# A change to a kernel

A Trainium2 kernel in raw Bass. Each change is traced through the code before it is run; then its result is given, and at the end why.

## The inputs

From the reference program:

~~~python
kernel_name = 'mk_gnn_resnorm_d2_gnn_r8_3687d6'
~~~

The reference program's inputs, by name, type and shape:

~~~text
x: float32 [12500, 64]
src: int32 [200000]
dst: int32 [200000]
edge_attr_64: float32 [200000, 64]
edge_weight: float32 [200000]
L1_gnn_WQ: float32 [64, 64]
L1_gnn_bQ: float32 [64]
L1_gnn_WK: float32 [64, 64]
L1_gnn_bK: float32 [64]
L1_gnn_WE: float32 [64, 64]
L1_gnn_bE: float32 [64]
L1_gnn_WV: float32 [64, 64]
L1_gnn_bV: float32 [64]
~~~

## The kernel

This version passes the check below. Parts that the changes do not touch are left out, as marked.

~~~python
import math
from contextlib import ExitStack
import concourse.bass as bass
from concourse import mybir
F32 = mybir.dt.float32
BF16 = mybir.dt.bfloat16
I32 = mybir.dt.int32
U32 = mybir.dt.uint32
ALU = mybir.AluOpType
ACT = mybir.ActivationFunctionType
AX = mybir.AxisListType.X
P = 128
# ... lines 13 to 17 left out
GE = GT * P
# ... lines 19 to 21 left out
NB = 10
ROUND = 12582912.0
TILES = 1568
PAIRS = TILES // 2
RUN = 8
DENSE_TILES = 1088
DENSE_COLS = 6144
SUM_TILES = 140
# ... lines 30 to 36 stand in the diff
ROWS = 6
DENSE_ITERS = 78
# ... lines 39 to 47 stand in the diff
LN_BLOCKS = 14
KVQ_BLOCKS = 7
EDGE_BUFS = 6
KV_BUFS = 4
BASE_TURNS = 24
PUT_BUFS = 3
ARENA = 30720
QUART = 32
SPAN = P // QUART + 1
class Chain:
    def __init__(self, eng, sem, base=0):
        self.eng, self.sem, self.base, self.n = eng, sem, base, 0
    def __call__(self, ins):
        self.n += 1
        ins.then_inc(self.sem, 1)
        self.eng.wait_ge(self.sem, self.base + self.n)
def general(nc, ctx, sem, x, src, dst, edge_attr, edge_weight, WQ, bQ, WK, bK, WE, bE, WV, bV, out):
    N, D = x.shape
    E = src.shape[0]
    DH = D // HEADS
    NJ = -(-N // P // (2 * NB)) * 2 * NB
# ... lines 69 to 71 left out
    NT = P * NJ
# ... lines 73 to 75 left out
    EP = NCH * CE
    NQ = EP // GE
    QB = -(-NQ // P)
# ... lines 79 to 88 left out
    edge_rows = nc.dram_tensor("edge_rows", [EP + P, D], F32).ap()
# ... lines 90 to 101 left out
    x_sb = sb("x_sb", [P, NJ * D])
    u_sb = sb("u_sb", [P, NJ * D])
# ... lines 104 to 126 left out
    ones = sb("ones", [P, NJ])
# ... lines 128 to 133 left out
    first = sb("first", [P, 1])
# ... lines 135 to 142 left out
    prev_nat, dst_f, prev_f = nat_f[:, 0].bitcast(I32), nat_f[:, 1], nat_f[:, 2]
    src_f = sums[:, :, :].rearrange("p a e -> p (a e)")[:, 0:QB * GE].rearrange("p (r i) -> p r i", i=GE)
# ... lines 145 to 148 left out
    src_hi, src_lo, dst_hi, dst_lo = (digits[:, a] for a in range(4))
    HOT = 2 * P + 3 * NJ
    HB = 4
# ... lines 152 to 190 left out
    class EdgeSems:
        def __init__(self, name, parts):
            def one(what):
                return sem(f"{what}_{name}")
            def pair(what):
                return [sem(f"{what}_{name}{b}") for b in range(2)]
# ... lines 197 to 213 left out
    S_ATT = EdgeSems("att", 1)
# ... lines 215 to 249 left out
    def run_sp(sp):
        sp.wait_ge(cleared, 1)
        for a, nat in ((src, src_nat), (dst, dst_nat), (edge_weight, w_nat)):
            full = (QB - 1) * P
            sp.dma_start(nat[:, 0:QB - 1, :], a[0:full * GE].rearrange("(r p i) -> p r i", p=P, i=GE)).then_inc(loaded_e, 16)
            sp.dma_start(nat[0:QF - full, QB - 1, :], a[full * GE:QF * GE].rearrange("(p i) -> p i", i=GE)).then_inc(loaded_e, 16)
            sp.dma_start(nat[QF - full:QF - full + 1, QB - 1, 0:REST], a[QF * GE:E].rearrange("(p i) -> p i", p=1)).then_inc(loaded_e, 16)
# ... lines 257 to 259 left out
        sp.dma_start(prev_nat[:, 1:QB - 1, :], dst[P * GE - 1:full * GE - 1].rearrange("(r p i) -> p r i", p=P, i=GE)).then_inc(loaded_e, 16)
        sp.dma_start(prev_nat[0:QF - full, QB - 1, :], dst[full * GE - 1:QF * GE - 1].rearrange("(p i) -> p i", i=GE)).then_inc(loaded_e, 16)
        sp.dma_start(prev_nat[QF - full:QF - full + 1, QB - 1, 0:REST], dst[QF * GE - 1:E - 1].rearrange("(p i) -> p i", p=1)).then_inc(loaded_e, 16)
# ... lines 263 to 270 left out
        sp.dma_start(same_rows[0:full * GE].rearrange("(r p i) -> p r i", p=P, i=GE), same_nat[:, 0:QB - 1, :]).then_inc(same_stored, 16)
        sp.dma_start(same_rows[full * GE:NQ * GE].rearrange("(p i) -> p i", i=GE), same_nat[0:NQ - full, QB - 1, :]).then_inc(same_stored, 16)
# ... lines 273 to 275 left out
        def zero_ends(S, F):
            rows, half = edge_rows, P // 2
            end = rows.shape[0] - P
            for b in range(2):
                sp.dma_start(rows[end + b * half:end + (b + 1) * half, :], zeros[0:half, 0:D]).then_inc(S.rows_stored[b], 16)
        def load_same(S, b, at):
            rows = P if S is S_ATT else D
# ... lines 283 to 412 left out
    def run_act(act):
# ... lines 414 to 420 left out
        size = (EP + NT) * D // (4 * P)
# ... lines 422 to 495 left out
    def run_dve(dve):
        v = nc.vector
        link = Chain(dve, vec_pre)
# ... lines 499 to 512 left out
        for a, to in ((0, src_pf), (1, dst_pf), (2, w_p[:, 0:NT_TILES])):
            to_v = to.rearrange("p (q u) -> p u q", u=GT)
            for r in range(QB):
                rows = min(P, NQ - r * P)
# ... lines 517 to 730 left out
    def run_pe(pe):
# ... lines 732 to 742 left out
        for nat in (src_f, dst_f, w_nat):
            for r in range(QB):
                rows = min(P, NQ - r * P)
# ... lines 746 to 846 left out
def window_starts(E, N, top):
    runs, low = [], 0
    for s in range(0, PAIRS, RUN):
        at = (s + RUN / 2) * 2 * P / E
        slope = round(2 * N * at * 2 * P / E)
        first = round(N * at * at - P / 2 - slope * (RUN - 1) / 2)
# ... lines 853 to 859 left out
        low = first + slope * (RUN - 1) if n == RUN else top
    return runs
def pieces(lo, hi, size):
    at = lo
# ... lines 864 to 867 left out
def fast(nc, ctx, sem, run_sem, flag, flag_ready, x, src, dst, edge_attr, edge_weight, WQ, bQ, WK, bK, WE, bE, WV, bV, out):
    N, D = x.shape
# ... lines 870 to 872 left out
    NB = -(-N // P)
    NT = NB * P
    LAST = N - (NB - 1) * P
    NQ = TILES // 4
    QB = -(-NQ // P)
# ... lines 878 to 881 left out
    RUNS = window_starts(E, N, NT - P)
    BASE = [first + slope * r for _, n, first, slope in RUNS for r in range(n)]
    assert len(BASE) == PAIRS and all(a <= b <= a + P for a, b in zip(BASE, BASE[1:])) and BASE[-1] + P >= NT
    assert BASE[DENSE_TILES // 2 - 1] + P <= DENSE_COLS
    GROUPS = -(-DENSE_COLS // GROUP)
    WIDTH = [min(GROUP, DENSE_COLS - g * GROUP) for g in range(GROUPS)]
# ... lines 888 to 891 left out
    SPILL_ROWS = SPILL * P
    GROUP_NODES = [HALF if g else NT for g in range(GROUPS)]
    GROUP_ROW = [TRASH_ROWS + sum(GROUP_NODES[:g]) + g * SPILL_ROWS for g in range(GROUPS)]
    DENSE_ROWS = GROUP_ROW[-1] + GROUP_NODES[-1] + SPILL_ROWS
    FOLD_TILES = DENSE_TILES - SUM_TILES
    assert TRASH_ROWS * GROUP >= DENSE_TILES * P and sum(n for n, near in CHUNKS[:SUM_CHUNKS]) * STREAMS == SUM_TILES
    assert BASE[(SUM_TILES - 1) // 2] + P <= GROUP
    DENSE_BLOCKS = DENSE_COLS // P
# ... lines 900 to 913 left out
    x_sb = sb("x_sb", [P, NB * D])
    u_sb = sb("u_sb", [P, NB * D])
    src_idx = sb("src_idx", [P, TILES], I32)
    w_tab = sb("w_tab", [P, TILES])
    rel = sb("rel", [P, TILES])
    ident = sb("ident", [P, P])
    halves = sb("halves", [P, D])
    iota_f = sb("iota_f", [P, P])
    prior = sb("prior", [P, 2 * P])
    earlier = prior[:, P:2 * P]
    blank = sb("blank", [P, GROUP])
    ones = sb("ones", [P, P])
    spare = sb("spare", [P, STREAMS])
# ... lines 927 to 932 left out
    bad = sb("bad", [P, 7])
    bad_all = sb("bad_all", [1, 4])
# ... lines 935 to 938 left out
    arena = sb("arena", [P, ARENA])
    banks = ctx.enter_context(nc.psum_tensor("banks", [P, 8, 512], F32))
# ... lines 941 to 953 left out
    carve = Carver()
    base = carve(TILES)
    src_f = carve(TILES)
    dst_f = carve(TILES)
# ... lines 958 to 964 stand in the diff
    dst_step = carve(TILES)
    key = carve(DENSE_TILES)
    dense_idx = carve(DENSE_TILES, dt=I32)
    add_idx = carve(DENSE_TILES, dt=I32)
    add_w = carve(DENSE_TILES)
    repeats = carve(STREAMS)
    keep = carve(STREAMS, dt=I32)
# ... lines 972 to 978 stand in the diff
    quarters = carve(QUART)
    deg_sums = junk.rearrange("p s e -> p (s e)")[:, 0:4 * NB]
    same_before = carve(FOLD_TILES)
    trash = carve(FOLD_TILES)
    nth_tile = carve(FOLD_TILES)
    fold_keep = carve(STREAMS, LOAD_ROUNDS[1], dt=I32)
    fold_else = carve(STREAMS, LOAD_ROUNDS[1], dt=I32)
    spill_top = carve(8)
    spill_no = carve(8)
    spill_count = carve(2)
    spill_slot = carve(SPILL, 8)
    spill_at = carve(8, 3)
    spill_list = carve(SPILL, 3)
    spill_edge = carve(SPILL, dt=I32)
    spill_dst = carve(SPILL, dt=I32)
    spill_w = carve(SPILL)
    spill_row = carve(SPILL, 2)
# ... lines 996 to 1005 stand in the diff
    src_nf, dst_nf, key_nf = nat_f[:, 0], nat_f[:, 1], nat_f[:, 2]
    low_ni = nat_f[:, 0].bitcast(I32)
    carve = Carver()
# ... lines 1009 to 1019 left out
    carve = Carver()
# ... lines 1021 to 1036 left out
    carve.at = edges_end
    x1T = carve(2, KVQ_BLOCKS * P)
    kvq = carve(2, KVQ_BLOCKS, 3 * D)
    pads_set, consts, nat_loaded, w_loaded = sem("pads_set"), sem("consts"), sem("nat_loaded"), sem("w_loaded")
# ... lines 1041 to 1047 stand in the diff
    spill_hots = sem("spill_hots")
    spill_listed = sem("spill_listed")
    spill_named = sem("spill_named")
    spill_fetched = sem("spill_fetched")
    spill_ready = sem("spill_ready")
    spill_written = sem("spill_written")
    spill_vec = sem("spill_vec")
    spill_gathered = run_sem("spill_gathered")
    planes_act = run_sem("planes_act")
    planes_dve = run_sem("planes_dve")
# ... lines 1058 to 1064 stand in the diff
    rows_loaded = [sem("rows_loaded0"), sem("rows_loaded1")]
    rows_done = sem("rows_done")
    summed = sem("summed")
    adds_ready = sem("adds_ready")
    added = [sem(f"added{s}") for s in range(STREAMS)]
# ... lines 1070 to 1142 left out
    WIN, OFF = windows(DENSE_TILES // 2, ITERS, TPI // 2)
    DONE = finished(WIN, FIRST_BLOCK)
    LOOPS = ITERS + 1
    DUE = [[] for _ in range(LOOPS)]
    DUE_UPTO = [0] * LOOPS
    for i, blocks in enumerate(DONE):
        at = i + 2 if i < ITERS - 3 else ITERS - 1 if i < ITERS - 1 else ITERS
# ... lines 1150 to 1154 left out
    A_WIN, A_OFF = windows(0, ATT, 4)
# ... lines 1156 to 1184 left out
    assert all(sum(1 for m in z if ITEMS[m][0] == "pair") <= PLANES for z in ITEMS_IN)
# ... lines 1186 to 1211 left out
        at = GROUP_ROW[g] + (GROUP_NODES[g] if kind == "spill" else 0) + j * P
        return dense_v[at:at + P, :]
    UPDATES = []
    for i in range(LOOPS):
        late = [b for b in DUE[i] if b >= DENSE_BLOCKS]
# ... lines 1217 to 1220 left out
    assert max(GROUP_AT) < LOOPS
    UPDATED_AT = {}
    for n, (kind, i, what) in enumerate(UPDATES):
        for b in (what if kind == "tail" else GROUP_BLOCKS[what]):
# ... lines 1225 to 1237 stand in the diff
    LOAD_OF = [(n, i) for n, (c, first, m) in enumerate(LOADS) for i in range(m)]
    HOT_BATCHES = TILES // HB
    ADDS_READY, ready = [], 0
    for n, (c, i, m) in enumerate(LOADS):
        ADDS_READY += [ready + 1] * m if c >= SUM_CHUNKS else [ready + 1 + z for z in range(m)]
        ready = ADDS_READY[-1]
# ... lines 1244 to 1251 stand in the diff
        at, rows = GROUP_ROW[g], GROUP_NODES[g] + SPILL_ROWS
        return sp.dma_start(dense_v[at:at + rows, c0:c1].rearrange("(j p) c -> p j c", p=P), blank[:, c0:c1].unsqueeze(1).broadcast_to([P, rows // P, c1 - c0]))
    def setup_sp(sp):
        sp.wait_ge(pads_set, 1)
        for a, nat in ((dst, dst_nat), (src, src_nat), (edge_weight, w_nat)):
            done = w_loaded if a is edge_weight else nat_loaded
            sp.dma_start(nat[:, 0:QB - 1, :], a[0:FULL * GE].rearrange("(r p i) -> p r i", p=P, i=GE)).then_inc(done, 16)
            sp.dma_start(nat[0:QF - FULL, QB - 1, :], a[FULL * GE:QF * GE].rearrange("(p i) -> p i", i=GE)).then_inc(done, 16)
# ... lines 1260 to 1269 stand in the diff
            sp.dma_start(to, of.rearrange("(p f) -> p f", p=1)).then_inc(tables, 16)
        sp.wait_ge(tail_cleared, 1)
        sp.wait_ge(rows_done, ROUNDS)
        sp.dma_start(x_sb[:, 0:(NB - 1) * D].rearrange("p (j f) -> p j f", f=D), x[0:(NB - 1) * P, :].rearrange("(j p) f -> p j f", p=P)).then_inc(x_loaded, 16)
        sp.dma_start(x_sb[0:LAST, (NB - 1) * D:NB * D], x[(NB - 1) * P:N, :]).then_inc(x_loaded, 16)
# ... lines 1275 to 1277 left out
        for a in range(8):
            sp.dma_start(e_bias[:, a, :], bE.partition_broadcast(P)).then_inc(tables, 16)
    def run_sp(sp):
# ... lines 1281 to 1301 left out
        for a in range(ATT):
# ... lines 1303 to 1316 left out
            sp.dma_start(att_buf(a)[:, 0:upto], dst[t0:t0 + upto].partition_broadcast(P)).then_inc(win_loaded[n], 16)
        n_y = 0
        for c in range(NB // LN_BLOCKS):
# ... lines 1320 to 1322 left out
            sp.dma_start(out[j0 * P:whole * P, :].rearrange("(j p) f -> p j f", p=P), u_sb[:, j0 * D:whole * D].rearrange("p (j f) -> p j f", f=D)).then_inc(y_stored, 16)
            n_y += 1
            if whole < j1:
                sp.dma_start(out[whole * P:N, :], u_sb[0:LAST, whole * D:NB * D]).then_inc(y_stored, 16)
                n_y += 1
        sp.wait_ge(y_stored, 16 * n_y)
    def setup_pool(pool):
# ... lines 1330 to 1334 left out
        pool.memset(ones[:, :], 1.0).then_inc(consts, 1)
        pool.wait_ge(consts, 1)
        pool.affine_select(out=ident[:, :], in_=ident[:, :], compare_op=ALU.not_equal, fill=1.0, base=0, pattern=[[-1, P]], channel_multiplier=1)
        pool.affine_select(out=earlier, in_=earlier, compare_op=ALU.is_gt, fill=0.0, base=0, pattern=[[-1, P]], channel_multiplier=1).then_inc(consts, 1)
        pool.iota(trash, pattern=[[P, FOLD_TILES]], base=SUM_TILES * P, channel_multiplier=1, allow_small_or_imprecise_dtypes=True)
        pool.iota(nth_tile, pattern=[[1, FOLD_TILES]], base=1, channel_multiplier=0, allow_small_or_imprecise_dtypes=True)
        pool.iota(spill_no, pattern=[[1, 8]], base=1, channel_multiplier=0, allow_small_or_imprecise_dtypes=True)
# ... lines 1342 to 1344 left out
        for at, n, first, slope in RUNS:
# ... lines 1346 to 1349 left out
        pool.wait_ge(consts, 4)
        pool.affine_select(out=halves[:, :], in_=halves[:, :], compare_op=ALU.not_equal, fill=1.0, base=-D, pattern=[[-1, D]], channel_multiplier=1).then_inc(consts, 1)
        gp = nc.gpsimd
        for r in range(ROUNDS):
# ... lines 1354 to 1363 stand in the diff
            if r == ROUNDS - FETCH_AT:
                pool.wait_ge(spill_named, 1)
                for of, to in ((src, spill_src), (dst, spill_dst), (edge_weight, spill_w)):
                    for b in range(SPILL):
                        gp.indirect_dma_start(out=to[:, b:b + 1], out_offset=None, in_=of.rearrange("(e o) -> e o", o=1),
                                             in_offset=bass.IndirectOffsetOnAxis(ap=spill_edge[:, b:b + 1].bitcast(U32), axis=0)).then_inc(spill_fetched, 16)
            pool.wait_ge(adds_ready, ADDS_READY[r])
            for s, t in enumerate(round_tiles(r)):
                if i and not folded:
                    pool.wait_ge(added[s], 16 * r)
                if not CHUNKS[c][1]:
                    gp.indirect_dma_start(out=dense, out_offset=bass.IndirectOffsetOnAxis(ap=add_idx[:, t:t + 1].bitcast(U32), axis=0),
                                         in_=add_w[:, t:t + 1], in_offset=None, compute_op=ALU.add).then_inc(added[s], 16)
                else:
                    idx = add_idx if folded else dense_idx
                    gp.indirect_dma_start(out=dense, out_offset=bass.IndirectOffsetOnAxis(ap=idx[:, t:t + 1].bitcast(U32), axis=0),
                                         in_=add_w[:, t:t + 1], in_offset=None).then_inc(added[s], 16)
# ... lines 1381 to 1404 left out
        for at, n, first, slope in RUNS:
# ... lines 1406 to 1416 left out
    def setup_act(act):
        act.wait_ge(key_made, 1)
        act.dma_start(key_rows[0:FULL * GE].rearrange("(r p i) -> p r i", p=P, i=GE), key_nf[:, 0:QB - 1, :]).then_inc(key_stored, 16)
        act.wait_ge(key_stored, 16)
        act.wait_ge(nat_copied, 12)
        def load_rows(n):
            c, i, m = LOADS[n]
            size, near = CHUNKS[c]
# ... lines 1425 to 1431 stand in the diff
        for rnd in range(ROUNDS):
# ... lines 1433 to 1440 stand in the diff
                if n >= 2:
                    act.wait_ge(hots_used, n - 1)
                for t in range(HB):
                    col = n * HB + t
# ... lines 1445 to 1450 left out
        act.dma_start(node_rows[0].rearrange("(j p) f -> p j f", p=P), u_sb[:, :].rearrange("p (j f) -> p j f", f=D)).then_inc(node_first, 16)
# ... lines 1452 to 1532 left out
        at = P + 8 * BASE_TURNS + a % 2 * 8 * HEADS
# ... lines 1534 to 1538 left out
    def setup_dve(dve):
        v = nc.vector
        link = Chain(dve, pre)
        for nat in (dst_nat, src_nat):
            v.memset(nat[:, QB - 1, :], 0)
        v.memset(w_nat[:, QB - 1, :], 0.0).then_inc(pads_set, 1)
# ... lines 1545 to 1548 left out
        def copy_turned(n, to):
            to_v = to.rearrange("p (q u) -> p u q", u=4)
            for r in range(QB):
                rows = min(P, NQ - r * P)
                m = n * QB + r
                dve.wait_ge(nat_turned, m + 1)
                v.tensor_copy(to_v[:, :, r * P:r * P + rows], banks[:, m % 4, :].rearrange("p (u q) -> p u q", u=4)[:, :, 0:rows]).then_inc(nat_copied, 1)
# ... lines 1556 to 1578 left out
        link(v.tensor_scalar(src_hi[:, d], src_hi[:, d], float(DENSE_ROWS - 1), None, ALU.min))
        link(v.tensor_copy(dense_idx, src_hi[:, d]))
        link(v.tensor_scalar(dense_idx, dense_idx, GROUP.bit_length() - 1, None, ALU.logical_shift_left))
        link(v.tensor_scalar(tmp_i[:, d], dst_i[:, d], GROUP - 1, None, ALU.bitwise_and))
# ... lines 1583 to 1620 stand in the diff
            link(v.tensor_scalar(tmp_i, src_idx[:, :], 7, None, ALU.logical_shift_right))
            link(v.tensor_copy(src_hi, tmp_i))
        def dst_digits():
# ... lines 1624 to 1636 stand in the diff
            dve.wait_ge(consts, 5)
            v.tensor_tensor(quarters, halves[:, 0:QUART], halves[:, QUART:2 * QUART], ALU.add).then_inc(quarters_set, 1)
        iota_ps = banks[:, 7, 0:P]
        prior_ps = banks[:, 7, P:3 * P]
# ... lines 1641 to 1643 left out
        def hots(n):
            if n >= 2:
                dve.wait_ge(hots_used, n - 1)
            at = slice(n * HB, (n + 1) * HB)
            def is_digit(to, digit, size):
                return v.tensor_tensor(to, iota_ps[:, 0:size].unsqueeze(1).broadcast_to([P, HB, size]), digit[:, at].unsqueeze(2).broadcast_to([P, HB, size]), ALU.is_equal)
            is_digit(hot_hi[:, n % 2, :, 0:NB], src_hi, NB)
# ... lines 1651 to 1656 stand in the diff
            load, at = LOAD_OF[rnd]
            if at == 0:
# ... lines 1659 to 1665 stand in the diff
                    v.scalar_tensor_tensor(junk[:, s, 0:P], keys[:, s, e], key[:, t:t + 1], weights[:, s, e], ALU.is_equal, ALU.mult, accum_out=add_w[:, t:t + 1])
                    last = v.scalar_tensor_tensor(junk[:, s, P:2 * P], keys[:, s, e], key[:, t:t + 1], earlier_ps, ALU.is_equal, ALU.mult, accum_out=repeats[:, s:s + 1])
                last.then_inc(rows_done, 1)
                dve.wait_ge(rows_done, rnd + 1)
                vec = Chain(dve, summed, rnd * 3)
                v.tensor_scalar(keep, repeats, 0.0, -1.0, ALU.is_gt, ALU.add)
                vec(v.scalar_tensor_tensor(elsewhere, repeats, 0.0, spare[:, :], ALU.is_gt, ALU.mult))
                cols = slice(CHUNK_AT[c], CHUNK_AT[c] + size * STREAMS)
                idx = add_idx[:, cols].rearrange("p (s i) -> p s i", s=STREAMS)[:, :, i]
                vec(v.tensor_tensor(idx, dense_idx[:, cols].rearrange("p (s i) -> p s i", s=STREAMS)[:, :, i], keep, ALU.bitwise_and))
                vec(v.tensor_tensor(idx, idx, elsewhere, ALU.bitwise_or))
            elif c >= SUM_CHUNKS:
# ... lines 1678 to 1681 left out
                dve.wait_ge(rows_done, rnd + 1)
# ... lines 1683 to 1691 left out
            else:
# ... lines 1693 to 1698 left out
                dve.wait_ge(rows_done, rnd + 1)
            if rnd + 1 == ROUNDS or ADDS_READY[rnd + 1] > ADDS_READY[rnd]:
                dve.sem_inc(adds_ready, 1)
            if rnd == 0:
# ... lines 1703 to 1761 stand in the diff
        fin(v.tensor_scalar(deg[:, 1, :], banks[:, 6, P:P + NB], 1.0, None, ALU.add))
        v.tensor_scalar(inv_out[:, :], deg[:, 0, :], 0.0, None, ALU.is_gt)
        fin(v.tensor_scalar(inv_in9[:, :], deg[:, 1, :], 0.0, 1.0 - ALPHA, ALU.is_gt, ALU.mult))
# ... lines 1765 to 1779 left out
        dve.wait_ge(spill_fetched, 16 * 3 * SPILL)
# ... lines 1781 to 1784 left out
        late(v.scalar_tensor_tensor(spill_row[:, :, 1], spill_row[:, :, 1], float(HALF + SPILL_ROWS), spill_base, ALU.mult, ALU.add))
        late(v.tensor_scalar(spill_row[:, :, 1], spill_row[:, :, 1], float(DENSE_ROWS - 1), None, ALU.min))
        late(v.tensor_copy(spill_idx, spill_row[:, :, 1]))
        late(v.tensor_scalar(spill_idx, spill_idx, GROUP.bit_length() - 1, None, ALU.logical_shift_left))
# ... lines 1789 to 1796 stand in the diff
        dve.wait_ge(node_first, 16)
        v.tensor_scalar(flag[:, :], bad_all[:, 3:4], 0.0, None, ALU.is_gt).then_inc(flag_ready, 1)
    def run_dve(dve):
        v = nc.vector
        iota_ps = banks[:, 7, 0:P]
# ... lines 1802 to 1808 left out
        def add_window(k, i):
            n = k * ITERS + i
            win = banks[:, 5 + (k * LOOPS + i) % 2, :]
            first, size = WIN[i]
# ... lines 1813 to 1845 left out
        for k in range(STEPS):
            if k == STEPS - 1:
                v.memset(out_scale[:, :], 1.0)
            for i in range(LOOPS):
# ... lines 1850 to 1855 left out
                if done:
                    dve.wait_ge(turned, DUE_STAGES * k + sum(1 for z in DUE[:i + 1] if z))
                    parts = banks[:, 3 + (k * LOOPS + i) % 2, 0:256].rearrange("p (j f) -> p j f", f=D)
                    late = [b for b in done if b < DENSE_BLOCKS]
# ... lines 1860 to 1912 left out
        def picks(a):
# ... lines 1914 to 1924 left out
            v.tensor_tensor(pick[:, a % 2, :].rearrange("p (r e) -> p r e", r=4), att_buf(a).rearrange("p (r e) -> p r e", r=4), base_ps.unsqueeze(2).broadcast_to([P, 4, 2 * P]), ALU.is_equal).then_inc(pick_made, 1)
            v.tensor_tensor(put[:, a % PUT_BUFS, :, :], iota_ps.unsqueeze(1).broadcast_to([P, 8, P]), rel[:, t].unsqueeze(2).broadcast_to([P, 8, P]), ALU.is_equal).then_inc(pick_made, 1)
# ... lines 1927 to 1936 left out
        def add_messages(a):
            win = banks[:, 5 + a % 2, :]
            first, size = A_WIN[a]
# ... lines 1940 to 1980 left out
    def setup_pe(pe):
# ... lines 1982 to 1984 left out
        for nat in (dst_nf, src_nf, w_nat):
            if nat is w_nat:
                pe.wait_ge(w_loaded, 16 * 3)
            for r in range(QB):
                rows = min(P, NQ - r * P)
                if n >= 4:
                    pe.wait_ge(nat_copied, n - 3)
                for u in range(4):
                    last = nc.tensor.transpose(banks[:, n % 4, u * P:u * P + rows], nat[0:rows, r, u * P:(u + 1) * P], ident[0:rows, 0:rows])
                last.then_inc(nat_turned, 1)
                n += 1
        pe.wait_ge(bad_counted, 1)
        nc.tensor.matmul(banks[0:1, 6, 0:1], bad[:, 6:7], ones[:, 0:1], start=True, stop=True).then_inc(bad_summed, 1)
        mm = nc.tensor.matmul
        pe.wait_ge(consts, 5)
        mm(banks[:, 4, 0:NB], blank[:, 0:P], blank[:, 0:NB], start=True, stop=False, skip_group_check=True)
# ... lines 2001 to 2012 stand in the diff
            last.then_inc(hots_used, 1)
        pe.wait_ge(quarters_set, 1)
        pe.wait_ge(deg_copied, 1)
        for r in range(4):
# ... lines 2017 to 2030 stand in the diff
        def node_ready(k, b):
            if k == 0:
                if not asked[0]:
# ... lines 2034 to 2045 left out
        def item(k, m):
# ... lines 2047 to 2064 left out
            else:
                pe.wait_ge(spill_gathered, 16 * SPILL * (k + 1))
# ... lines 2067 to 2167 left out
def build(nc, x, src, dst, edge_attr, edge_weight, WQ, bQ, WK, bK, WE, bE, WV, bV, out):
    args = (x, src, dst, edge_attr, edge_weight, WQ, bQ, WK, bK, WE, bE, WV, bV, out)
    with ExitStack() as ctx:
        def sem(name):
            return ctx.enter_context(nc.semaphore(name))
# ... lines 2173 to 2186 left out
        def _(sp):
# ... lines 2188 to 2194 left out
        def _(pool):
# ... lines 2196 to 2202 left out
        def _(act):
# ... lines 2204 to 2210 left out
        def _(dve):
# ... lines 2212 to 2218 left out
        def _(pe):
# ... lines 2220 to 2246 left out
~~~

## The check

Each version is built for the chip and then run in the instruction-level simulator with its race detector on. The run must end, and the outputs must be finite and agree with the reference within bounds. A version can fail by a data race, a semaphore race, a deadlock, NaN or inf, wrong values, a read of memory that it has not written, or a refusal by the build. The simulator fills memory that was never written with NaN and refuses most reads of bytes that still belong to an earlier tile.

## Change 1, to the kernel above

~~~diff
--- before.py
+++ after.py
@@ -30,7 +30,6 @@
 TRASH_ROWS = 136
 SPILL = 2
 GROUP = 1024
-FIRST_COLS = 128
 TPI = 6
 SLOTS = 7
 PLANES = 4
@@ -39,9 +38,10 @@
 RAW_SPAN = 0.92
 AGG = 16 * P
 STREAMS = 4
-CHUNKS = [(19, 0), (16, 2), (36, 1), (36, 1), (33, 1), (33, 1), (33, 1), (33, 1), (33, 1)]
+CHUNKS = [(19, 0), (16, 2), (36, 1), (36, 1), (36, 1), (36, 1), (33, 1), (15, 1), (14, 1), (13, 1), (11, 1), (7, 1)]
 SUM_CHUNKS = 2
-FETCH_AT = 8
+FETCH_AT = 12
+HOT_FROM = 3
 LOAD_ROUNDS = (5, 5, 3)
 HB = 8
 FAR = 17
@@ -958,7 +958,7 @@
     dst_i = carve(TILES, dt=I32)
     tmp_i = carve(TILES, dt=I32)
     ROW = max(n + 2 * near for near, n in enumerate(LOAD_ROUNDS)) * P
-    assert 2 * STREAMS * ROW <= carve.at and STREAMS * ROW + STREAMS * LOAD_ROUNDS[0] * P <= (NB - 1) * D
+    assert 2 * STREAMS * ROW <= carve.at and STREAMS * ROW <= 2 * QB * GE and 3 * QB * GE <= (NB - 1) * D
     src_lo = carve(TILES)
     src_hi = carve(TILES)
     dst_lo = carve(TILES)
@@ -972,7 +972,6 @@
     elsewhere = carve(STREAMS, dt=I32)
     junk = carve(STREAMS, 5 * P)
     hot_lo = carve(2, HB, P)
-    hot_at = carve.at
     hot_hi = carve(2, HB, NB + SPAN)
     hot_hw = carve(2, HB, NB + SPAN)
     hot_dst = carve(2, HB, QUART)
@@ -996,10 +995,10 @@
     spill_idx = carve(SPILL, dt=I32)
     spill_low = carve(SPILL, dt=I32)
     spill_base = carve(SPILL)
-    spill_hot = hot_lo.rearrange("p a t e -> p (a t e)")[:, 0:8 * P].rearrange("p (i e) -> p i e", e=P), arena[:, hot_at:hot_at + 8 * P].rearrange("p (i e) -> p i e", e=P)
-    FIRST_ROW = LOAD_ROUNDS[0] * P
-    row_at = [(u_sb, 0, ROW), (x_sb, 0, ROW)], [(arena, 0, ROW), (arena, STREAMS * ROW, ROW)], [(u_sb, STREAMS * ROW, FIRST_ROW), (x_sb, STREAMS * ROW, FIRST_ROW)]
-    rows_at = [[z[:, at:at + STREAMS * size].rearrange("p (s e) -> p s e", s=STREAMS) for z, at, size in kinds] for kinds in row_at]
+    spill_hot = [u_sb[:, at:at + 8 * P].rearrange("p (i e) -> p i e", e=P) for at in range(STREAMS * ROW, STREAMS * ROW + SPILL * 8 * P, 8 * P)]
+    assert STREAMS * ROW + SPILL * 8 * P <= NB * D
+    row_at = [(u_sb, 0), (arena, 0)], [(x_sb, 0), (arena, STREAMS * ROW)]
+    row_in = [[z[:, at:at + STREAMS * ROW].rearrange("p (s e) -> p s e", s=STREAMS) for z, at in kinds] for kinds in row_at]
     nat_i = u_sb[:, 0:3 * QB * GE].rearrange("p (a r i) -> p a r i", a=3, i=GE)
     src_nat, dst_nat, w_nat = nat_i[:, 0].bitcast(I32), nat_i[:, 1].bitcast(I32), nat_i[:, 2]
     nat_f = x_sb[:, 0:3 * QB * GE].rearrange("p (a r i) -> p a r i", a=3, i=GE)
@@ -1041,7 +1040,7 @@
     nat_floats, nat_turned, nat_copied = sem("nat_floats"), sem("nat_turned"), sem("nat_copied")
     bad_counted, bad_summed, pre, blank_set = sem("bad_counted"), sem("bad_summed"), sem("pre"), sem("blank_set")
     first_cleared = sem("first_cleared")
-    dense_cleared = [sem(f"dense_cleared{g}") for g in range(GROUPS)]
+    dense_cleared = [[sem(f"dense_cleared{g}_{h}") for h in range(2 if g else 1)] for g in range(GROUPS)]
     fold_vec = sem("fold_vec")
     spill_counted = sem("spill_counted")
     spill_based = sem("spill_based")
@@ -1058,7 +1057,7 @@
     pair_used = run_sem("pair_used")
     tables = sem("tables")
     key_made = sem("key_made")
-    digits_made = sem("digits_made")
+    checks_made = sem("checks_made")
     key_stored = sem("key_stored")
     tail_cleared = sem("tail_cleared")
     x_loaded = sem("x_loaded")
@@ -1225,13 +1224,14 @@
             UPDATED_AT[b] = n
     assert len(UPDATED_AT) == NB
     ROUNDS = DENSE_TILES // STREAMS
-    ROUND_OF = [(c, i) for c, (n, near) in enumerate(CHUNKS) for i in range(n)]
+    CHUNK_ORDER = list(range(len(CHUNKS) - 1, SUM_CHUNKS - 1, -1)) + list(range(SUM_CHUNKS))
+    ROUND_OF = [(c, i) for c in CHUNK_ORDER for i in range(CHUNKS[c][0])]
+    FOLD_ROUNDS = sum(n for n, near in CHUNKS[SUM_CHUNKS:])
     CHUNK_AT = [STREAMS * sum(n for n, near in CHUNKS[:c]) for c in range(len(CHUNKS))]
     assert len(ROUND_OF) == ROUNDS and all(n >= FAR + 2 for n, near in CHUNKS if not near)
-    LOADS = [(c, i, min(LOAD_ROUNDS[near], n - i)) for c, (n, near) in enumerate(CHUNKS) for i in range(0, n, LOAD_ROUNDS[near])]
-    row_in = [rows_at[2 if n % 2 and c == 0 else n % 2] for n, (c, i, m) in enumerate(LOADS)]
-    assert CHUNKS[0][1] == 0 and all(near for n, near in CHUNKS[1:])
-    FIRST_ARENA = min(n for n, z in enumerate(row_in) if z is rows_at[1])
+    LOADS = [(c, i, min(LOAD_ROUNDS[CHUNKS[c][1]], CHUNKS[c][0] - i)) for c in CHUNK_ORDER for i in range(0, CHUNKS[c][0], LOAD_ROUNDS[CHUNKS[c][1]])]
+    assert all(near == 1 for n, near in CHUNKS[SUM_CHUNKS:]) and STREAMS * FOLD_ROUNDS == FOLD_TILES
+    FIRST_SUM = min(n for n, (c, i, m) in enumerate(LOADS) if c < SUM_CHUNKS)
     LOADED = [0] * len(LOADS)
     for n, (c, i, m) in enumerate(LOADS):
         LOADED[n] = (16 if c >= SUM_CHUNKS else 32) + (LOADED[n - 2] if n >= 2 else 0)
@@ -1244,8 +1244,10 @@
     def round_tiles(r):
         c, i = ROUND_OF[r]
         return [CHUNK_AT[c] + s * CHUNKS[c][0] + i for s in range(STREAMS)]
+    PLACE_AT, NAME_AT = FOLD_ROUNDS + 4, FOLD_ROUNDS + 9
+    PACE = [3 if c == 0 else 2 for c, i in ROUND_OF]
     def hots_upto(rnd):
-        return max(0, rnd + 1 - CHUNKS[0][0]) * HOT_BATCHES // (ROUNDS - CHUNKS[0][0])
+        return sum(PACE[HOT_FROM:rnd + 1]) * HOT_BATCHES // sum(PACE[HOT_FROM:])
     def att_buf(a):
         return dst_end if a == ATT - 1 else dst_in[:, a % EDGE_BUFS, :]
     def clear(sp, g, c0, c1):
@@ -1260,10 +1262,13 @@
             sp.dma_start(nat[QF - FULL:QF - FULL + 1, QB - 1, 0:REST], a[QF * GE:E].rearrange("(p i) -> p i", p=1)).then_inc(done, 16)
         sp.wait_ge(blank_set, 1)
         sp.dma_start(dense_v[0:1, :], blank[0:1, :]).then_inc(first_cleared, 16)
-        clear(sp, 0, 0, FIRST_COLS).then_inc(first_cleared, 16)
-        sp.wait_ge(rows_loaded[0], 32)
-        for g in range(GROUPS):
-            clear(sp, g, 0 if g else FIRST_COLS, WIDTH[g]).then_inc(dense_cleared[g], 16)
+        clear(sp, GROUPS - 1, GROUP // 2, GROUP).then_inc(dense_cleared[GROUPS - 1][1], 16)
+        sp.wait_ge(rows_loaded[0], 16)
+        clear(sp, GROUPS - 1, 0, GROUP // 2).then_inc(dense_cleared[GROUPS - 1][0], 16)
+        for g in range(GROUPS - 2, 0, -1):
+            clear(sp, g, GROUP // 2, GROUP).then_inc(dense_cleared[g][1], 16)
+            clear(sp, g, 0, GROUP // 2).then_inc(dense_cleared[g][0], 16)
+        clear(sp, 0, 0, GROUP).then_inc(dense_cleared[0][0], 16)
         for to, of in ((w_kvq[0:D, 0:D], WK), (w_kvq[0:D, D:2 * D], WV), (w_kvq[0:D, 2 * D:3 * D], WQ)):
             sp.dma_start(to, of).then_inc(tables, 16)
         for to, of in ((w_kvq[D:D + 1, 0:D], bK), (w_kvq[D:D + 1, D:2 * D], bV), (w_kvq[D:D + 1, 2 * D:3 * D], bQ)):
@@ -1354,10 +1359,13 @@
             c, i = ROUND_OF[r]
             folded = c >= SUM_CHUNKS
             if i == 0:
-                top = BASE[(CHUNK_AT[c] + CHUNKS[c][0] * STREAMS) // 2 - 1] + P - 1
-                pool.wait_ge(first_cleared, 32)
-                for g in range(top // GROUP + 1 if top >= FIRST_COLS else 0):
-                    pool.wait_ge(dense_cleared[g], 16)
+                low = BASE[CHUNK_AT[c] // 2]
+                top = BASE[(CHUNK_AT[c] + CHUNKS[c][0] * STREAMS - 1) // 2] + P - 1
+                pool.wait_ge(first_cleared, 16)
+                for g in range(low // GROUP, top // GROUP + 1):
+                    for h, z in enumerate(dense_cleared[g]):
+                        if not g or low < g * GROUP + (h + 1) * GROUP // 2 and top >= g * GROUP + h * GROUP // 2:
+                            pool.wait_ge(z, 16)
                 if r and not folded:
                     for s in range(STREAMS):
                         pool.wait_ge(added[s], 16 * r)
@@ -1425,7 +1433,7 @@
             at = (CHUNK_AT[c] + i - near) * P
             for a, of in enumerate((key_rows,) if c >= SUM_CHUNKS else (key_rows, edge_weight)):
                 rows = of[at:at + size * STREAMS * P].rearrange("(s e) -> s e", s=STREAMS)[:, 0:(m + 2 * near) * P]
-                act.dma_start(row_in[n][a][:, :, 0:(m + 2 * near) * P], rows.partition_broadcast(P)).then_inc(rows_loaded[n % 2], 16)
+                act.dma_start(row_in[n % 2][a][:, :, 0:(m + 2 * near) * P], rows.partition_broadcast(P)).then_inc(rows_loaded[n % 2], 16)
         load_rows(0)
         load_rows(1)
         n = 0
@@ -1433,8 +1441,8 @@
             load, at = LOAD_OF[rnd]
             if at == LOADS[load][2] - 1 and load + 2 < len(LOADS):
                 act.wait_ge(rows_done, rnd + 1)
-                if load + 2 == FIRST_ARENA:
-                    act.wait_ge(digits_made, 1)
+                if load + 2 == FIRST_SUM:
+                    act.wait_ge(checks_made, 1)
                 load_rows(load + 2)
             while n < hots_upto(rnd):
                 act.wait_ge(hots_made, n + 1)
@@ -1583,38 +1591,38 @@
         link(v.tensor_tensor(dense_idx, dense_idx, tmp_i[:, d], ALU.bitwise_or))
         link(v.tensor_copy(src_hi[:, d], tmp_i[:, d]))
         link(v.scalar_tensor_tensor(key, key, float(GROUP), src_hi[:, d], ALU.mult, ALU.add))
+        z = slice(SUM_TILES, DENSE_TILES)
+        link(v.tensor_scalar(dst_lo[:, z], dst_lo[:, z], -2.0, 1.0, ALU.mult, ALU.add))
+        link(v.tensor_tensor(add_w[:, z], dst_lo[:, z], w_tab[:, z], ALU.mult))
         dve.wait_ge(consts, 3)
         half, edge = E // P, E % P
-        def signs():
-            z = slice(SUM_TILES, DENSE_TILES)
-            link(v.tensor_scalar(dst_lo[:, z], dst_lo[:, z], -2.0, 1.0, ALU.mult, ALU.add))
-            link(v.tensor_tensor(add_w[:, z], dst_lo[:, z], w_tab[:, z], ALU.mult))
         def count_outside():
             v.memset(bad[:, :], 0.0)
             link(v.tensor_tensor(rel[:, :], dst_f, base, ALU.subtract))
             v.memset(rel[:, half + 1:TILES], 0.0)
             link(v.memset(rel[edge:P, half:half + 1], 0.0))
-            link(v.tensor_scalar(src_lo, rel[:, :], 0.0, None, ALU.is_lt))
-            link(v.tensor_reduce(bad[:, 0:1], src_lo, AX, ALU.add))
+            link(v.tensor_scalar(src_f, rel[:, :], 0.0, None, ALU.is_lt))
+            link(v.tensor_reduce(bad[:, 0:1], src_f, AX, ALU.add))
         def count_beyond():
-            link(v.tensor_scalar(src_hi, rel[:, :], float(P - 1), None, ALU.is_gt))
-            link(v.tensor_reduce(bad[:, 1:2], src_hi, AX, ALU.add))
+            link(v.tensor_scalar(src_f, rel[:, :], float(P - 1), None, ALU.is_gt))
+            link(v.tensor_reduce(bad[:, 1:2], src_f, AX, ALU.add))
             v.memset(rel[:, half + 1:TILES], -1.0)
             link(v.memset(rel[edge:P, half:half + 1], -1.0))
         def count_far():
             far = DENSE_TILES - FAR
-            link(v.tensor_tensor(dst_lo[:, 0:far], dst_f[:, 0:far], dst_f[:, FAR:DENSE_TILES], ALU.is_equal))
-            link(v.tensor_reduce(bad[:, 2:3], dst_lo[:, 0:far], AX, ALU.add))
+            link(v.tensor_tensor(src_f[:, 0:far], dst_f[:, 0:far], dst_f[:, FAR:DENSE_TILES], ALU.is_equal))
+            link(v.tensor_reduce(bad[:, 2:3], src_f[:, 0:far], AX, ALU.add))
         def count_near(reach):
             first = CHUNK_AT[[near for n, near in CHUNKS].index(reach)] - reach
             size = (CHUNK_AT + [DENSE_TILES])[max(c for c, (n, near) in enumerate(CHUNKS) if near == reach) + 1] - first
-            link(v.tensor_tensor(dst_lo[:, 0:size], dst_f[:, first:first + size], dst_f[:, first + reach:first + size + reach], ALU.is_equal))
-            link(v.tensor_reduce(bad[:, 2 + reach:3 + reach], dst_lo[:, 0:size], AX, ALU.add))
+            link(v.tensor_tensor(src_f[:, 0:size], dst_f[:, first:first + size], dst_f[:, first + reach:first + size + reach], ALU.is_equal))
+            link(v.tensor_reduce(bad[:, 2 + reach:3 + reach], src_f[:, 0:size], AX, ALU.add))
         def count_negative():
-            link(v.tensor_scalar(src_lo, w_tab[:, :], 0.0, None, ALU.is_lt))
-            link(v.tensor_reduce(bad[:, 5:6], src_lo, AX, ALU.add))
+            link(v.tensor_scalar(src_f, w_tab[:, :], 0.0, None, ALU.is_lt))
+            link(v.tensor_reduce(bad[:, 5:6], src_f, AX, ALU.add))
             link(v.tensor_reduce(bad[:, 6:7], bad[:, 0:6], AX, ALU.add))
             dve.sem_inc(bad_counted, 1)
+            dve.sem_inc(checks_made, 1)
         def src_digits():
             link(v.tensor_scalar(tmp_i, src_idx[:, :], P - 1, None, ALU.bitwise_and))
             link(v.tensor_copy(src_lo, tmp_i))
@@ -1624,13 +1632,12 @@
             link(v.tensor_scalar(tmp_i, dst_i, QUART - 1, None, ALU.bitwise_and))
             link(v.tensor_copy(dst_lo, tmp_i))
             link(v.tensor_scalar(tmp_i, dst_i, QUART.bit_length() - 1, None, ALU.logical_shift_right))
-            link(v.tensor_copy(dst_f, tmp_i))
+            link(v.tensor_copy(src_f, tmp_i))
         def dst_steps():
             link(v.tensor_copy(dst_i, base))
             link(v.tensor_scalar(dst_i, dst_i, QUART.bit_length() - 1, None, ALU.logical_shift_right))
-            link(v.tensor_copy(src_f, dst_i))
-            link(v.tensor_tensor(dst_step, dst_f, src_f, ALU.subtract))
-            dve.sem_inc(digits_made, 1)
+            link(v.tensor_copy(dst_step, dst_i))
+            link(v.tensor_tensor(dst_step, src_f, dst_step, ALU.subtract))
         def read_bad():
             dve.wait_ge(bad_summed, 1)
             v.tensor_copy(bad_all[:, 0:1], banks[0:1, 6, 0:1])
@@ -1651,6 +1658,35 @@
             is_digit(hot_hi[:, n % 2, :, NB:NB + SPAN], dst_step, SPAN)
             is_digit(hot_lo[:, n % 2], src_lo, P)
             is_digit(hot_dst[:, n % 2], dst_lo, QUART).then_inc(hots_made, 1)
+        late = Chain(dve, spill_vec)
+        def count_spill():
+            late(v.scalar_tensor_tensor(nth_tile, same_before, 0.0, nth_tile, ALU.is_gt, ALU.mult))
+            v.max(spill_top, nth_tile)
+            late(v.tensor_scalar(same_before, same_before, 0.0, None, ALU.is_gt))
+            late(v.tensor_reduce(spill_count[:, 0:1], same_before, AX, ALU.add))
+            late(v.tensor_scalar(spill_count[:, 1:2], spill_count[:, 0:1], 8.0, None, ALU.is_gt))
+            dve.sem_inc(spill_counted, 1)
+        def place_spill():
+            dve.wait_ge(spill_based, 1)
+            v.tensor_scalar(bad_all[:, 1:2], banks[0:1, 6, 8:9], float(SPILL_ROWS), None, ALU.is_gt)
+            v.tensor_copy(bad_all[:, 2:3], banks[0:1, 6, 9:10])
+            v.tensor_scalar(spill_at[:, :, 2], spill_top, 0.0, None, ALU.is_gt)
+            v.tensor_scalar(spill_at[:, :, 0], spill_top, float(SUM_TILES - 1), None, ALU.add)
+            v.tensor_copy(spill_at[:, :, 1], spare[:, 0:1].broadcast_to([P, 8]))
+            late(v.tensor_tensor(spill_no, spill_no, banks[:, 6, 0:1].broadcast_to([P, 8]), ALU.add))
+            late(v.tensor_tensor(spill_no, spill_no, spill_at[:, :, 2], ALU.mult))
+            for b in range(SPILL):
+                late(v.tensor_scalar(spill_slot[:, b, :], spill_no, -1.0 - b * P, None, ALU.add))
+            late(v.tensor_reduce(bad_all[:, 3:4], bad_all[:, 0:3], AX, ALU.add))
+            for b in range(SPILL):
+                late(v.tensor_tensor(spill_hot[b], iota_ps.unsqueeze(1).broadcast_to([P, 8, P]), spill_slot[:, b, :].unsqueeze(2).broadcast_to([P, 8, P]), ALU.is_equal))
+            dve.sem_inc(spill_hots, 1)
+        def name_spill():
+            dve.wait_ge(spill_listed, 1)
+            late(v.tensor_copy(spill_list, banks[:, 6, 16:16 + 4 * SPILL].rearrange("p (b c) -> p b c", b=SPILL)[:, :, 0:3]))
+            late(v.scalar_tensor_tensor(spill_row[:, :, 0], spill_list[:, :, 0], float(P), spill_list[:, :, 1], ALU.mult, ALU.add))
+            late(v.tensor_copy(spill_edge, spill_row[:, :, 0]))
+            dve.sem_inc(spill_named, 1)
         fold = Chain(dve, fold_vec)
         made = 0
         for rnd in range(ROUNDS):
@@ -1659,7 +1695,7 @@
                 dve.wait_ge(rows_loaded[load % 2], LOADED[load])
             c, i = ROUND_OF[rnd]
             size, near = CHUNKS[c]
-            keys, weights = row_in[load]
+            keys, weights = row_in[load % 2]
             if not near:
                 e = slice(at * P, (at + 1) * P)
                 for s, t in enumerate(round_tiles(rnd)):
@@ -1703,59 +1739,37 @@
                 dve.wait_ge(key_stored, 16)
                 v.memset(x_sb[:, (NB - 1) * D:NB * D], 0.0).then_inc(tail_cleared, 1)
                 v.memset(w_e2[:, :], 0.0).then_inc(tail_cleared, 1)
+            if rnd == 0:
+                src_digits()
             if rnd == 1:
-                signs()
+                dst_digits()
             if rnd == 2:
+                dst_steps()
+            if rnd == 6:
                 count_outside()
-            if rnd == 3:
+            if rnd == 8:
                 count_beyond()
-            if rnd == 4:
+            if rnd == 10:
                 count_far()
-            if rnd == 5:
+            if rnd == 12:
                 count_near(1)
-            if rnd == 6:
+            if rnd == 14:
                 count_near(2)
-            if rnd == 7:
+            if rnd == 16:
                 count_negative()
-            if rnd == 8:
-                src_digits()
-            if rnd == 9:
-                dst_digits()
-            if rnd == 10:
-                dst_steps()
-            if rnd == 11:
+            if rnd == 20:
                 read_bad()
+            if rnd == FOLD_ROUNDS - 1:
+                count_spill()
+            if rnd == PLACE_AT:
+                place_spill()
+            if rnd == NAME_AT:
+                name_spill()
             for n in range(made, hots_upto(rnd)):
                 hots(n)
             made = hots_upto(rnd)
-        late = Chain(dve, spill_vec)
-        late(v.scalar_tensor_tensor(nth_tile, same_before, 0.0, nth_tile, ALU.is_gt, ALU.mult))
-        v.max(spill_top, nth_tile)
-        late(v.tensor_scalar(same_before, same_before, 0.0, None, ALU.is_gt))
-        late(v.tensor_reduce(spill_count[:, 0:1], same_before, AX, ALU.add))
-        late(v.tensor_scalar(spill_count[:, 1:2], spill_count[:, 0:1], 8.0, None, ALU.is_gt))
-        dve.sem_inc(spill_counted, 1)
         dve.wait_ge(hots_used, HOT_BATCHES)
         v.tensor_copy(deg_sums, banks[:, 5, 0:4 * NB]).then_inc(deg_copied, 1)
-        dve.wait_ge(spill_based, 1)
-        v.tensor_scalar(bad_all[:, 1:2], banks[0:1, 6, 8:9], float(SPILL_ROWS), None, ALU.is_gt)
-        v.tensor_copy(bad_all[:, 2:3], banks[0:1, 6, 9:10])
-        v.tensor_scalar(spill_at[:, :, 2], spill_top, 0.0, None, ALU.is_gt)
-        v.tensor_scalar(spill_at[:, :, 0], spill_top, float(SUM_TILES - 1), None, ALU.add)
-        v.tensor_copy(spill_at[:, :, 1], spare[:, 0:1].broadcast_to([P, 8]))
-        late(v.tensor_tensor(spill_no, spill_no, banks[:, 6, 0:1].broadcast_to([P, 8]), ALU.add))
-        late(v.tensor_tensor(spill_no, spill_no, spill_at[:, :, 2], ALU.mult))
-        for b in range(SPILL):
-            late(v.tensor_scalar(spill_slot[:, b, :], spill_no, -1.0 - b * P, None, ALU.add))
-        late(v.tensor_reduce(bad_all[:, 3:4], bad_all[:, 0:3], AX, ALU.add))
-        for b in range(SPILL):
-            late(v.tensor_tensor(spill_hot[b], iota_f[:, :].unsqueeze(1).broadcast_to([P, 8, P]), spill_slot[:, b, :].unsqueeze(2).broadcast_to([P, 8, P]), ALU.is_equal))
-        dve.sem_inc(spill_hots, 1)
-        dve.wait_ge(spill_listed, 1)
-        late(v.tensor_copy(spill_list, banks[:, 6, 16:16 + 4 * SPILL].rearrange("p (b c) -> p b c", b=SPILL)[:, :, 0:3]))
-        late(v.scalar_tensor_tensor(spill_row[:, :, 0], spill_list[:, :, 0], float(P), spill_list[:, :, 1], ALU.mult, ALU.add))
-        late(v.tensor_copy(spill_edge, spill_row[:, :, 0]))
-        dve.sem_inc(spill_named, 1)
         fin = Chain(dve, deg_vec)
         v.tensor_scalar(deg[:, 0, :], banks[:, 4, 0:NB], 1.0, None, ALU.add)
         dve.wait_ge(deg_turned, 1)
@@ -1789,8 +1803,9 @@
         late(v.tensor_tensor(spill_idx, spill_idx, spill_low, ALU.bitwise_or))
         dve.sem_inc(spill_ready, 1)
         dve.wait_ge(tables, 16 * 16)
-        for g in range(GROUPS):
-            dve.wait_ge(dense_cleared[g], 16)
+        for halves_cleared in dense_cleared:
+            for z in halves_cleared:
+                dve.wait_ge(z, 16)
         for z in added:
             dve.wait_ge(z, 16 * ROUNDS)
         dve.wait_ge(spill_written, 16 * SPILL)
@@ -2001,12 +2016,22 @@
         upto = BASE[-1] // QUART + SPAN
         mm(banks[:, 5, 0:upto], blank[:, 0:P], blank[:, 0:upto], start=True, stop=False, skip_group_check=True)
         for n in range(HOT_BATCHES):
+            if n == hots_upto(FOLD_ROUNDS - 1):
+                pe.wait_ge(spill_counted, 1)
+                mm(banks[:, 6, 0:1], earlier, spill_count[:, 0:1], start=True, stop=True, skip_group_check=True)
+                mm(banks[0:1, 6, 8:10], ones[:, 0:1], spill_count[:, 0:2], start=True, stop=True, skip_group_check=True).then_inc(spill_based, 1)
+            if n == hots_upto(PLACE_AT):
+                pe.wait_ge(spill_hots, 1)
+                for b in range(SPILL):
+                    for i in range(8):
+                        last = mm(banks[:, 6, 16 + 4 * b:16 + 4 * b + 3], spill_hot[b][:, i, :], spill_at[:, i, :], start=i == 0, stop=i == 7, skip_group_check=True)
+                last.then_inc(spill_listed, 1)
+            end = n == HOT_BATCHES - 1
             pe.wait_ge(hots_scaled, n + 1)
             for t in range(HB):
-                col = n * HB + t
-                s0 = BASE[col // 2] // QUART
-                end = n == HOT_BATCHES - 1
                 mm(banks[:, 4, 0:NB], hot_lo[:, n % 2, t, :], hot_hw[:, n % 2, t, 0:NB], start=False, stop=end and t == HB - 1, skip_group_check=True)
+            for t in range(HB):
+                s0 = BASE[(n * HB + t) // 2] // QUART
                 at = t % 4 * QUART
                 last = mm(banks[at:at + QUART, 5, s0:s0 + SPAN], hot_dst[:, n % 2, t, :], hot_hw[:, n % 2, t, NB:NB + SPAN],
                           start=False, stop=end, tile_position=(0, at), skip_group_check=True)
@@ -2017,14 +2042,6 @@
             last = mm(banks[r * QUART:(r + 1) * QUART, 6, P:P + NB], quarters, deg_sums.rearrange("p (b r) -> p r b", r=4)[:, r, :],
                       start=True, stop=True, tile_position=(0, r * QUART), skip_group_check=True)
         last.then_inc(deg_turned, 1)
-        pe.wait_ge(spill_counted, 1)
-        mm(banks[:, 6, 0:1], earlier, spill_count[:, 0:1], start=True, stop=True, skip_group_check=True)
-        mm(banks[0:1, 6, 8:10], ones[:, 0:1], spill_count[:, 0:2], start=True, stop=True, skip_group_check=True).then_inc(spill_based, 1)
-        pe.wait_ge(spill_hots, 1)
-        for b in range(SPILL):
-            for i in range(8):
-                last = mm(banks[:, 6, 16 + 4 * b:16 + 4 * b + 3], spill_hot[b][:, i, :], spill_at[:, i, :], start=i == 0, stop=i == 7, skip_group_check=True)
-        last.then_inc(spill_listed, 1)
     def run_pe(pe):
         mm = nc.tensor.matmul
         asked = [0]
~~~

### Trace

1. The diff, in order.
- Constants: `FIRST_COLS` goes, `CHUNKS` is resplit, `FETCH_AT = 12`, `HOT_FROM = 3`.
- The assert on `ROW` changes and `hot_at` goes.
- `spill_hot` moves to `u_sb`. `row_at`/`row_in` become two buffers: keys in `u_sb`/`x_sb`, weights in the low arena.
- `dense_cleared` becomes a list of semaphores per group, and `digits_made` becomes `checks_made`.
- `CHUNK_ORDER`, `ROUND_OF` and `LOADS` put the folded chunks first, highest first. `hots_upto` becomes a weighted sum.
- SP clears by half groups, from the last group down. Pool waits on the halves that its chunk touches.
- ACT uses `row_in[n % 2]` and waits on `checks_made` before the load numbered `FIRST_SUM`.
- DVE: the signs move ahead of the rounds, the checks use `src_f` as scratch, the digits move to rounds 0 to 2, the checks to rounds 6 to 16, `read_bad` to 20, and the spill work moves into the round loop.
- The final waits run over the halves.
- PE: the spill matmuls move into the batch loop, and the batch's matmuls are split into two loops over `t`.

2. Counts. 19+16+36·4+33+15+14+13+11+7 = 272 = `ROUNDS` (1088/4). `FOLD_ROUNDS` = 272-35 = 237, and 4·237 = 948 = `FOLD_TILES`. `SUM_TILES` = 140 = 35·4. The count asserts hold.

3. Row buffers. `ROW` = 7·128 = 896, so `STREAMS * ROW` = 3584. With QB = ceil(392/128) = 4 and a natural row of 512, `2 * QB * GE` = 4096 ≥ 3584. Does the key load into `x_sb[0:3584]` hit `key_nf`? That begins at 4096, so no. ACT waits `key_made` 1 and `nat_copied` 12 (three arrays of four rows) before `load_rows(0)`, so `u_sb` and the low part of `x_sb` are free. The spill masks end at 3584+2048 = 5632, within the 6144 floats that the natural arrays already take in `u_sb`. This closes.

4. Arena overlay. Weights rows cover arena 0..7168, that is `base`, `src_f`, `dst_f`, `dst_i` and part of `tmp_i`. Folded loads write only the keys, because the tuple is `(key_rows,)` for `c >= SUM_CHUNKS`. The first weights load waits `checks_made`, which `count_negative` raises after its last read of `src_f`. Are the digits finished by then? They run at rounds 0 to 2, before it on the same queue and linked. `dst_f` is no longer overwritten by `dst_digits`, so `count_outside` still reads true values. This closes.

5. Moved signs. `dst_lo[:, z]` and `w_tab[:, z]` are read before the rounds. The writer of `w_tab` is in omitted lines. It must run before round 0, because ACT needs `nat_copied` 12 before the row load that DVE awaits there. Its order against the preceding lines of the key work cannot be read. The reader comes after several linked instructions.

6. Clears. SP waits `rows_loaded[0]` ≥ 16, and load 0 is now folded, so it raises exactly 16. Load 2 raises it again only after DVE finished load 0's rounds. Pool's first chunk 11 starts at tile 4·265 = 1060, near the top columns. It awaits `first_cleared` 16 and the overlapping halves. SP issues all of them without depending on Pool's rounds. This closes.

7. Hot batches: how early do they now run? `HB = 8` gives `HOT_BATCHES` = 1568/8 = 196. The first 237 rounds have `PACE` 2, then 19 have 3, then 16 have 2. From index 3 the sum is 468+57+32 = 557.
- `hots_upto(3)` = 2·196//557 = 0.
- `hots_upto(4)` = 784//557 = 1.
- `hots_upto(5)` = 1176//557 = 2.
- `hots_upto(6)` = 1568//557 = 2.
- `hots_upto(7)` = 1960//557 = 3.
- `hots_upto(236)` = 164, `hots_upto(241)` = 169, `hots_upto(271)` = 196.
So DVE emits `hots(0)` at round 4, `hots(1)` at round 5 and `hots(2)` at round 7.

8. What does `hots(2)` need? `if n >= 2: dve.wait_ge(hots_used, n - 1)` asks for `hots_used` ≥ 1. The increment is PE's `last.then_inc(hots_used, 1)` at the end of batch 0. The PE program ahead of that batch is printed in this order: the transposes, `pe.wait_ge(bad_counted, 1)`, the matmul that raises `bad_summed`, `pe.wait_ge(consts, 5)`, the two zeroing matmuls, then `for n in range(HOT_BATCHES)`. No hunk moves the `bad_counted` wait.

9. Who raises `bad_counted`? Only `dve.sem_inc(bad_counted, 1)` in `count_negative()`, called at `if rnd == 16`. That lies nine rounds after round 7 on the same DVE program. A wait on DVE blocks everything behind it. The Trainium skill's overview gives each engine its own instruction stream and program counter, joined only by semaphores, so DVE cannot reach round 16 past this wait and PE cannot reach batch 0 past its own.
   The cycle: DVE at round 7 waits for `hots_used` 1; PE waits for `bad_counted` 1; that increment stands behind DVE's wait.

10. Could the constants of the old version show the same cycle? The old `hots_upto` gave 0 until round 19, while `count_negative` ran at round 7 and `read_bad` at 11. PE was released before any `hots(2)`. The new order reverses this, so the count does not close the suspicion.
   Could another increment of `hots_used` free DVE? ACT only waits on it: `act.wait_ge(hots_used, n - 1)`. The printed PE line is the only one that raises it, and its use as one per batch fits no second source.

11. Remaining places. PE's spill matmuls at n = 164 need `spill_counted`, raised at round 236 before that round's hots; batch 164 is made later, so the order agrees. At n = 169 PE needs `spill_hots` from round 241, also raised before `hots(169)`. DVE at round 241 waits `spill_based`, which PE issues after batch 163 at the latest. `name_spill` at 246 awaits `spill_listed`, behind batch 168, made by then. Pool's fetch at round 260 waits `spill_named`, raised at 246. These would run if the early cycle were absent. Bank 6 is shared by `read_bad` and the spill sums, far apart and joined by `bad_summed` and `spill_counted`.

12. Weighing. Steps 3 to 6 found no race or bad operand in the printed lines before round 7. The cycle of steps 8 and 9 depends on no timing: on every schedule DVE stops before `hots(2)` and PE before its first hot batch, while ACT runs out of batches to scale and Pool waits for later `adds_ready`. The forecast is a deadlock during setup, before any output is stored.

Verdict before the run: it deadlocks (chance of passing: 3 in 100).

### Result

The version deadlocked.

~~~text
DeadlockException: Deadlock detected!
simulate(): machine quiescent with 52 timeline(s) still parked — deadlock:
  core 0 I-34501: parked on SemWait { wait: SyncWait { sync_type: semaphore, id: 153, ant_name: Some("hots_made"), wait_mode: sem_ge_imm, wait_value: Some(3), wait_reg: None }, receive_overhead_ns: 4 }
  core 0 I-49991: parked on SemWait { wait: SyncWait { sync_type: semaphore, id: 155, ant_name: Some("hots_used"), wait_mode: sem_ge_imm, wait_value: Some(1), wait_reg: None }, receive_overhead_ns: 7 }
  core 0 I-76305: parked on SemWait { wait: SyncWait { sync_type: semaphore, id: 108, ant_name: Some("bad_counted"), wait_mode: sem_ge_imm, wait_value: Some(1), wait_reg: None }, receive_overhead_ns: 29 }
[cut]
~~~

## Trying a fix

Steps 8 and 9 found it: the message parks DVE on `hots_used` 1, PE on `bad_counted` 1 and ACT on `hots_made` 3. The rest is cut. PE must take early batches before the check sum, keeping its order after the writer of `blank`.

~~~diff
--- before.py
+++ after.py
@@ -2009,7 +2009,6 @@
                 last.then_inc(nat_turned, 1)
                 n += 1
-        pe.wait_ge(bad_counted, 1)
-        nc.tensor.matmul(banks[0:1, 6, 0:1], bad[:, 6:7], ones[:, 0:1], start=True, stop=True).then_inc(bad_summed, 1)
         mm = nc.tensor.matmul
+        pe.wait_ge(blank_set, 1)
         pe.wait_ge(consts, 5)
         mm(banks[:, 4, 0:NB], blank[:, 0:P], blank[:, 0:NB], start=True, stop=False, skip_group_check=True)
@@ -2017,4 +2016,7 @@
         mm(banks[:, 5, 0:upto], blank[:, 0:P], blank[:, 0:upto], start=True, stop=False, skip_group_check=True)
         for n in range(HOT_BATCHES):
+            if n == hots_upto(16):
+                pe.wait_ge(bad_counted, 1)
+                mm(banks[0:1, 6, 0:1], bad[:, 6:7], ones[:, 0:1], start=True, stop=True).then_inc(bad_summed, 1)
             if n == hots_upto(FOLD_ROUNDS - 1):
                 pe.wait_ge(spill_counted, 1)
~~~

`hots_upto(16)` is 28·196//557 = 9. Batches 0 to 8 are made by round 16, so PE reaches the sum; batch 9 comes later, and `read_bad` waits at round 20. The sum stays in bank 6, while the open sums use banks 4 and 5. The `blank_set` wait replaces ordering that the early `bad_counted` wait likely gave. The main risk is a race in the moved digits, checks or spill work that the deadlock hid. Chance of passing: 80 in 100.

The patched version deadlocked.

~~~text
DeadlockException: Deadlock detected!
simulate(): machine quiescent with 42 timeline(s) still parked — deadlock:
  core 0 I-12581: parked on SemWait { wait: SyncWait { sync_type: semaphore, id: 148, ant_name: Some("adds_ready"), wait_mode: sem_ge_imm, wait_value: Some(54), wait_reg: None }, receive_overhead_ns: 8 }
  core 0 I-36226: parked on SemWait { wait: SyncWait { sync_type: semaphore, id: 153, ant_name: Some("hots_made"), wait_mode: sem_ge_imm, wait_value: Some(165), wait_reg: None }, receive_overhead_ns: 4 }
  core 0 I-52457: parked on SemWait { wait: SyncWait { sync_type: semaphore, id: 147, ant_name: Some("summed"), wait_mode: sem_ge_imm, wait_value: Some(712), wait_reg: None }, receive_overhead_ns: 7 }
  core 0 I-52459: parked on DeviceAcquire { device: Engine { engine: DVE, component: WAIT_STAGE }, role: OTHER, parts: DeviceParts { mask: 65535, mode: 0 } }
[cut]
~~~

### A second try, on top of the first

The first fault is gone: ACT now waits for `hots_made` 165, and 164 batches stand at round 236. It had hidden a second one. `summed` 712 comes from `vec = Chain(dve, summed, rnd * 3)` in the branch for `near` 0. Folded rounds take the 237 numbers 0 to 236, so chunk 0 begins at round 237 with base 711. No earlier round has raised `summed`, so its first link reaches 1 while the wait asks 712. Pool's `adds_ready` 54 fits: the folded chunks make 53 loads, and the next value stands behind DVE. The rest is cut. The reordering in `CHUNK_ORDER` set it off. A repair has to count only chunk 0's rounds, and `i` does. `LOADED`, `ADDS_READY` and the printed `added` waits follow the new order.

~~~diff
--- before.py
+++ after.py
@@ -1704,5 +1704,5 @@
                 last.then_inc(rows_done, 1)
                 dve.wait_ge(rows_done, rnd + 1)
-                vec = Chain(dve, summed, rnd * 3)
+                vec = Chain(dve, summed, i * 3)
                 v.tensor_scalar(keep, repeats, 0.0, -1.0, ALU.is_gt, ALU.add)
                 vec(v.scalar_tensor_tensor(elsewhere, repeats, 0.0, spare[:, :], ALU.is_gt, ALU.mult))
~~~

Each chunk 0 round makes three links, and `i` runs from 0 to 18, so the bases 0, 3, 6 match the increments and the last wait asks 57. Later waits for the spill work were ordered in step 11. What remains is risk: the left-out branch for chunk 1 may carry a similar base, and the late use of the arena rows or of bank 6 may race. None of these shows in the printed lines. Chance of passing: 80 in 100.

The patched version passed the check.

The run confirms that both hangs are gone; the patched version was not run on a chip. The patch cures both faults and keeps the new order of rounds. The `blank_set` wait guesses at left-out lines. It may be more order than needed. The literal in `hots_upto(16)` must follow `if rnd == 16:` if that round moves; one shared name for the two would keep them equal.

## Why change 1 failed

The first rule is that a wait blocks everything behind it on its engine. The Trainium skill's overview gives each engine its own instruction stream, with only semaphores to join it to the others.

The earlier kernel kept the same PE wait. It was protected because `count_negative` ran at round 7 and `hots(2)` came only at round 22. The cycle depends on no timing, so a chip would hang too.

The second rule: a `Chain` waits for its base plus its own increments, so the base has to equal what earlier rounds gave that semaphore. `rnd * 3` met this while chunk 0's rounds came first, as 0 to 18. With the folded rounds ahead of them, `i * 3` does.

The trace in hindsight. Steps 8 and 9 decided it, on the real cycle.

Step 11 is false: "These would run if the early cycle were absent". The first try removed the early cycle, and its run hung at round 237 on the base of `Chain(dve, summed, rnd * 3)`. The patched version sets that base to 0 there with `i * 3`, and it passed.

Step 10 is loose in "gave 0 until round 19", and false if it means that round 19 is the first nonzero one: round 19 gives 196//253 = 0 too, and the first nonzero value is 392//253 = 1 at round 20.

Step 5 rested on left-out lines for the writer of `w_tab`. The patched version keeps the moved signs and passed, so the check found no fault in that order.

To carry over. When rounds are reordered or work is moved earlier on one engine, recompute where each wait on another engine now stands, and check that whatever that engine must await before its increment is raised ahead of that wait. Recompute too every wait base derived from the round number.
